# A change to a kernel

A Trainium2 kernel in raw Bass. Each change is traced through the code before it is run; then its result is given, and at the end why.

## The inputs

From the reference program:

~~~python
kernel_name = 'mk_adj_resnorm_d2_adj_r2_eb8da8'
~~~

The reference program's inputs, by name, type and shape:

~~~text
x: float32 [5120, 64]
adj: float32 [5120, 5120]
L0_gnn_W_u: float32 [64, 64]
L0_gnn_diag_u: float32 [2048]
L0_gnn_par_u: float32 [2]
L0_gnn_W_i: float32 [64, 64]
L0_gnn_diag_i: float32 [3072]
L0_gnn_par_i: float32 [2]
L0_gnn_ln_gamma: float32 [64]
L0_gnn_ln_beta: float32 [64]
L1_gnn_weight: float32 [4, 64, 64]
L1_gnn_bias: float32 [64]
~~~

## The kernel

This version passes the check below. Parts that the changes do not touch are left out, as marked.

~~~python
from contextlib import ExitStack
import concourse.bass as bass
from concourse import mybir
F32 = mybir.dt.float32
BF16 = mybir.dt.bfloat16
ALU = mybir.AluOpType
ACT = mybir.ActivationFunctionType
AX = mybir.AxisListType.X
P = 128
H = 64
PH = 2 * H
Q32 = 32
BANK = 512
PW = 256
PB = PW // P
NQ = P // Q32
EPS = 1e-5
RAW = 2
TURNED = 2
MORE_TURNED = 2
AT = 2
SPAN = 2
SLOTS = 4
BESIDE = 2
ACROSS = 3
DMA = 16
def resnorm_chebyshev(nc, x, adj, W_u, diag_u, par_u, W_i, diag_i, par_i, gamma, beta, weight, bias, out):
    N = adj.shape[0]
    NU = diag_u.shape[0]
    NB = N // P
    NG = N // BANK
    NJ = N // PW
    GB = BANK // P
    NS = NG // 2
    SB = 2 * GB
    UB = NU // P
    assert x.shape[1] == H and N % (2 * BANK) == 0 and NU % P == 0 and NG % 2 == 0 and NJ % 2 == 0
    assert (2 * NG) % TURNED == 0 and UB % 2 == 0
    with ExitStack() as ctx:
        def sb(name, shape, dt=F32):
            return ctx.enter_context(nc.sbuf_tensor(name, shape, dt))
        def sem(name):
            return ctx.enter_context(nc.semaphore(name))
        panel_size = NB * PW
        shared = sb("shared", [P, 2 * panel_size + NB * H + PB * SB * P])
        panels = [shared[:, k * panel_size:(k + 1) * panel_size].rearrange("p (b c) -> p b c", c=PW)
                  for k in range(2)]
        at = 2 * panel_size
        e = shared[:, at:at + NB * H].rearrange("p (b f) -> p b f", f=H)
        at += NB * H
        low_turned = shared[:, at:at + PB * SB * P].rearrange("p (cc b r) -> p b cc r", cc=PB, r=P)
        sums1 = shared[:, 0:N]
        sums2 = shared[:, N:2 * N]
        norm_squares = [shared[:, N + n * BANK:N + (n + 1) * BANK] for n in range(NS)]
        norm_terms = [shared[:, N + (NS + n) * BANK:N + (NS + n + 1) * BANK] for n in range(NS)]
        at = 2 * N
        r_start = shared[:, at:at + NB * H].rearrange("p (k f) -> p k f", f=H)
        at += NB * H
        p_turned = shared[0:H, at:at + BANK]
        at += BANK
        o_turned = shared[:, at:at + BANK]
        at += BANK
        terms = sb("terms", [P, NB, 3 * H])
        xq = sb("xq", [P, NB, H])
        tile_size = GB * BANK
        raw_base = sb("raw", [P, 2 * SPAN * tile_size])
        turned_base = sb("turned", [P, TURNED * tile_size])
        raw = [raw_base[:, k * tile_size:(k + 1) * tile_size] for k in range(RAW)]
        turned = [turned_base[:, k * tile_size:(k + 1) * tile_size] for k in range(TURNED)]
        terms_flat = terms.rearrange("p k f -> p (k f)")
        across = terms_flat[:, 0:tile_size].rearrange("p (cc c b i) -> p cc c b i", cc=PB, c=NQ, i=Q32)
        spread = terms_flat[:, tile_size:2 * tile_size].rearrange("p (cc b r) -> p cc b r", cc=PB, r=P)
        pair_size = SPAN * tile_size
        beside = raw_base[:, pair_size:pair_size + tile_size].rearrange("p (cc c b i) -> p cc c b i", cc=PB, c=NQ, i=Q32)
        moved = raw_base[:, pair_size + tile_size:2 * pair_size].rearrange("p (cc b r) -> p cc b r", cc=PB, r=P)
        pairs = [raw_base[:, 0:pair_size], shared[:, at + pair_size:at + 2 * pair_size], shared[:, at:at + pair_size],
                 raw_base[:, pair_size:2 * pair_size]]
        turned += [shared[:, at + 2 * pair_size:at + 2 * pair_size + tile_size],
                   xq.rearrange("p k f -> p (k f)")[:, 0:tile_size]]
        ident = sb("ident", [P, P])
        centres = sb("centres", [P, PH])
        both = sb("both", [P, H])
        zeros = sb("zeros", [P, BANK], BF16)
        t_sum = sb("t_sum", [P, PW])
        t_cols = sb("t_cols", [P, 2, PB * H])
        t_quart = sb("t_quart", [P, GB * H])
        scratch = sb("scratch", [P, 4, BANK])
        at_turned = [scratch[:, 2 + k, :] for k in range(AT)]
        squares = sb("squares", [P, BANK])
        stats = sb("stats", [P, 3, 2 * GB])
        w_pair = sb("w_pair", [P, 2, PH])
        par = sb("par", [P, 4])
        scales = sb("scales", [P, 2])
        diag_rows = sb("diag_rows", [NB, P])
        diag = sb("diag", [P, NB])
        w = sb("w", [P, 4, H])
        w_sums1 = sb("w_sums1", [P, H])
        w_sums2 = sb("w_sums2", [P, H])
        w_sums3 = sb("w_sums3", [P, H])
        w_p = sb("w_p", [H, H])
        rows = sb("rows", [P, 3, H])
        bias_column = sb("bias_column", [P, 1])
        banks = [ctx.enter_context(nc.psum_tensor(f"bank{i}", [P, BANK], F32)) for i in range(8)]
        h_bank = banks[0:NS]
        t_bank = banks[5]
        turn_bank = banks[6:8]
        sum_bank = banks[6:8]
        back_bank = banks[5]
        odd_bank = banks[4]
        first_odd_bank = (banks[4], banks[3])
        pt_bank = banks[4]
        o_bank = banks[3]
        out_bank = banks[1:3]
        consts_loaded = sem("consts_loaded")
        diag_loaded = sem("diag_loaded")
        x_loaded = [sem(f"x_loaded{k}") for k in range(NS)]
        xq_loaded = sem("xq_loaded")
        xq_made = sem("xq_made")
        late_loaded = sem("late_loaded")
        zeroed = sem("zeroed")
        ident_made = sem("ident_made")
        diag_turned = sem("diag_turned")
        x_scaled = sem("x_scaled")
        x_turned = sem("x_turned")
        x_copied = sem("x_copied")
        e_product = sem("e_product")
        e_made = sem("e_made")
        seg_loaded = [[sem(f"seg_loaded{k}_{s}") for s in range(NS)] for k in range(2)]
        seg_done = sem("seg_done")
        at_made = sem("at_made")
        at_copied = sem("at_copied")
        at_used = sem("at_used")
        low_made = sem("low_made")
        low_used = sem("low_used")
        across_made = sem("across_made")
        beside_made = sem("beside_made")
        beside_moved = sem("beside_moved")
        beside_used = sem("beside_used")
        spread_made = sem("spread_made")
        spread_used = sem("spread_used")
        t_summed = sem("t_summed")
        t_copied = sem("t_copied")
        t_combined = sem("t_combined")
        t_ready = sem("t_ready")
        t_quartered = sem("t_quartered")
        h_copied = sem("h_copied")
        h_turned = sem("h_turned")
        y_copied = sem("y_copied")
        normed = sem("normed")
        norm_scaled = sem("norm_scaled")
        norm_squared = sem("norm_squared")
        first_odd_copied = sem("first_odd_copied")
        dve_step = sem("dve_step")
        pool_step = sem("pool_step")
        var_made = sem("var_made")
        root_made = sem("root_made")
        w_cleared = sem("w_cleared")
        raw_loaded = [sem(f"raw_loaded{k}") for k in range(RAW)]
        pair_loaded = [sem(f"pair_loaded{k}") for k in range(SLOTS)]
        tile_turned = sem("tile_turned")
        tile_used = sem("tile_used")
        fold_cleared = sem("fold_cleared")
        odd_copied = sem("odd_copied")
        row_copied = sem("row_copied")
        diag_used = sem("diag_used")
        u_copied = sem("u_copied")
        u_back = sem("u_back")
        u_written = sem("u_written")
        row_kept = sem("row_kept")
        late_diag_kept = sem("late_diag_kept")
        row_back = sem("row_back")
        row_written = sem("row_written")
        weights_made = sem("weights_made")
        xq_step = sem("xq_step")
        pt_turned = sem("pt_turned")
        pt_copied = sem("pt_copied")
        o_summed = sem("o_summed")
        o_copied = sem("o_copied")
        out_summed = sem("out_summed")
        out_taken = sem("out_taken")
        out_made = sem("out_made")
        last_stored = sem("last_stored")
        out_stored = [sem(f"out_stored{k}") for k in range(2)]
        SEGS = [NS - 1 - k for k in range(NS)]
        DOWN = [NG - 1 - k for k in range(NG)]
        TILED = BESIDE
        ITEMS = TILED * PB
        T1 = TILED * NG
        assert TILED == RAW and TILED == NS - 3 and TILED * GB == 2 * ITEMS and ITEMS % AT == 0
        assert NG == 10 and SPAN == 2
        FINISH = 4
        PAIR = 2 * NG
        ROWS2_ORDER = DOWN[1:]
        ROWS3 = [0, 7, 9, 8, 1, 6, 2, 5, 4, 3]
        LOW_BANK = {0: 6, 7: 7, 9: 0, 8: 6, 1: 7, 6: 6, 2: 7, 5: 6, 4: 7, 3: 6}
        UP, DIAG, LOW = range(3)
        LAST_LOW = [(7, 3), None, (7, 2), (7, 1), (7, 0), (9, 0), (8, 3), (8, 2), (8, 1), (8, 0), (1, 0),
                    (6, 2), (6, 1), (6, 0), (2, 0), (5, 2), (5, 1), (5, 0), (4, 1), (4, 0), (3, 1), (3, 0)]
        late = []
        open_diag = None
        for g in ROWS2_ORDER:
            for window in range(NG // SPAN - 1, (g + 1) // SPAN - 1, -1):
                late += [(UP, g, c) for c in (SPAN * window + 1, SPAN * window) if c > g]
                if open_diag is not None:
                    late += [(DIAG, open_diag, open_diag), (LOW, NG - 1, open_diag + 1), (LOW, NG - 1, open_diag)]
                    open_diag = None
            if g % SPAN == 0 and g > 0:
                open_diag = g
        for pair in LAST_LOW:
            late += [(LOW, pair[0], SPAN * pair[1] + 1), (LOW, pair[0], SPAN * pair[1])] if pair else [(LOW, 0, 0)]
        late_tiles = [(g, c) for _, g, c in late]
        up_end = [max(n for n, (kind, row, _) in enumerate(late) if kind == UP and row == g) for g in ROWS2_ORDER]
        low_start = [min(n for n, (kind, row, _) in enumerate(late) if kind == LOW and row == g) for g in ROWS3]
        low_end = [max(n for n, (kind, row, _) in enumerate(late) if kind == LOW and row == g) for g in ROWS3]
        assert low_end == sorted(low_end) and len(late) == NG * NG
        DIAGS = [g for kind, g, _ in late if kind == DIAG]
        needed = [min(n for n, (kind, row, c) in enumerate(late) if c == g and n > up_end[i])
                  for i, g in enumerate(ROWS2_ORDER)]
        write_at = [min(up_end[i] + 4, needed[i]) for i in range(NG - 1)]
        first_rows = [(g, DOWN[k + i]) for k in range(0, NG, 2) for g in range(2) for i in range(2)]
        T2 = T1 + NG * NG
        row_end = {n: T1 + ((n + 1) * NG if n else PAIR - 2) for n in range(NG)}
        ROWS1, ROWS2 = NG, 2 * NG - 1
        for i in range(NG - 1):
            row_end[ROWS1 + i] = T2 + up_end[i] + 1
        for j in range(NG):
            row_end[ROWS2 + j] = T2 + low_end[j] + 1
        def place1(g, c, n):
            return TURNED + g % 2 if g == c else n % TURNED
        def late_place(n):
            place = n % (TURNED + MORE_TURNED)
            if n >= TURNED + MORE_TURNED:
                return place, T2 + n - TURNED - MORE_TURNED
            return place, T2 - TURNED + place if place < TURNED else None
        all_tiles = first_rows + [(g, c) for g in range(2, NG) for c in DOWN] + late_tiles
        loads = []
        load_of = []
        held = {}
        for n, (g, c) in enumerate(all_tiles):
            key = (g, c // SPAN)
            u = held.get(key) if n >= NG * NG else len(loads) - 1
            if loads and u is not None and loads[u][0:2] == key and (n > NG * NG or u == len(loads) - 1):
                loads[u] = (*key, n)
            else:
                loads.append((*key, n))
                u = len(loads) - 1
            if n >= NG * NG:
                held[key] = u
            load_of.append(u)
        assert all(load_of[n] < SLOTS or loads[load_of[n] - SLOTS][2] < n for n in range(len(all_tiles)))
        def free_after(u):
            return T1 + loads[u - SLOTS][2] if u >= SLOTS else (T1 - 1, None, None, None)[u]
        def load_part(queue, u, q):
            g, window, _ = loads[u]
            rows_of = adj.rearrange("(w b g i) n -> w g i b n", b=GB * NQ, g=SPAN, i=Q32)[g // SPAN][g % SPAN]
            at_column = (window * NQ + q) * SPAN * P
            queue.dma_start(pairs[u % SLOTS][Q32 * q:Q32 * (q + 1), :].rearrange("p (b n) -> p b n", b=GB * NQ),
                            rows_of[:, :, at_column:at_column + SPAN * P]).then_inc(pair_loaded[u % SLOTS], DMA)
        def store(queue, n, q, stored):
            queue.dma_start(quarter(out, ROWS3[n], q),
                            by_chunk(scratch[Q32 * q:Q32 * (q + 1), 2 + n % 2, 0:GB * H], H)).then_inc(stored, DMA)
        def by_chunk(a, width):
            return a.rearrange("p (k f) -> p k f", f=width)
        def wide(a, count):
            return a.rearrange("p (k o) -> p k o", o=1).to_broadcast([P, count, H])
        def quarter(a, g, q):
            return a.rearrange("(w q c g j) f -> w g q j c f", q=NQ, c=GB, g=SPAN, j=Q32)[g // SPAN][g % SPAN][q]
        def chunk_order(a):
            return a.rearrange("p (q c j) -> p c q j", q=NQ, j=Q32)
        def split(a):
            return a.rearrange("p (c q j) -> p c q j", q=NQ, j=Q32)
        block = ctx.enter_context(nc.Block())
        @block.sync
        def _(sp):
            sp.dma_start(diag_rows[0:UB, :], diag_u.rearrange("(b p) -> b p", p=P)).then_inc(diag_loaded, DMA)
            sp.dma_start(diag_rows[UB:NB, :], diag_i.rearrange("(b p) -> b p", p=P)).then_inc(diag_loaded, DMA)
            x_rows = x.rearrange("(b p) f -> p b f", p=P)
            for k, s in enumerate(SEGS):
                b = slice(s * SB, (s + 1) * SB)
                sp.dma_start(e[:, b, :], x_rows[:, b, :]).then_inc(x_loaded[k], DMA)
            seg_rows = adj.rearrange("(s b p) c -> s p b c", p=P, b=SB)
            tile_rows = adj.rearrange("(g b i) c -> g i b c", b=BANK // Q32, i=Q32)
            def load_layer0_tile(k, last, column):
                if last is not None:
                    sp.wait_ge(tile_turned, last + 1 + RAW)
                for q in (0, 2, 1, 3):
                    sp.dma_start(raw[k][Q32 * q:Q32 * (q + 1), :].rearrange("p (b c) -> p b c", c=P),
                                 tile_rows[2 * SEGS[k] + 1][:, :, bass.ds(column + P * q, P)])\
                        .then_inc(raw_loaded[k], DMA)
            def load_panel(slot, uses, column, tiles=(), first=False):
                for k, s in enumerate(SEGS):
                    if k < TILED:
                        sp.wait_ge(seg_done, (uses * 2 + slot) * TILED + (k + 1))
                    elif not first:
                        sp.wait_ge({BESIDE: beside_made, ACROSS: across_made}.get(k, low_made), uses * 2 + (slot - 1))
                    sp.dma_start(panels[slot][:, s * SB:(s + 1) * SB, :], seg_rows[s][:, :, bass.ds(column, PW)])\
                        .then_inc(seg_loaded[slot][s], DMA)
                    if k in (1, 3) and k // 2 < len(tiles):
                        load_layer0_tile(*tiles[k // 2])
            load_panel(0, 0, 0, first=True)
            load_panel(1, 0, PW, [(0, None, 0)], first=True)
            with sp.Fori(2, NJ // 2 + 1) as pair:
                end = sp.snap(pair * BANK)
                load_panel(0, pair - 1, end - 2 * PW, [(1, (pair - 1) * TILED - 3, end - 2 * BANK)])
                load_panel(1, pair - 1, end - PW, [(0, (pair - 1) * TILED - TILED, end - BANK)])
            load_layer0_tile(1, T1 - 1 - TILED, (NG - 1) * BANK)
            for u in range(len(loads)):
                if u == 1:
                    sp.wait_ge(at_made, NJ * ITEMS)
                elif u == 2:
                    sp.wait_ge(at_made, NJ * ITEMS)
                    sp.wait_ge(across_made, NJ)
                    sp.wait_ge(beside_made, NJ)
                elif u == 3:
                    sp.wait_ge(beside_used, NJ + 1)
                else:
                    sp.wait_ge(tile_turned, free_after(u) + 1 + RAW)
                for q in (1, 0):
                    load_part(sp, u, q)
            for n in (NG - 2, NG - 1):
                sp.wait_ge(out_made, n + 1)
                for q in range(NQ if n == NG - 2 else NQ // 2):
                    store(sp, n, q, last_stored)
            sp.wait_ge(last_stored, DMA * NQ * 2)
        @block.gpsimd
        def _(pool):
            nc.gpsimd.memset(ident[:, :], 0.0).then_inc(pool_step, 1)
            nc.gpsimd.memset(both[:, :], 0.0).then_inc(pool_step, 1)
            pool.wait_ge(pool_step, 2)
            nc.gpsimd.affine_select(out=ident[:, :], in_=ident[:, :], compare_op=ALU.not_equal, fill=1.0,
                                    base=0, pattern=[[-1, P]], channel_multiplier=1).then_inc(ident_made, 1)
            nc.gpsimd.affine_select(out=both[:, :], in_=both[:, :], compare_op=ALU.not_equal, fill=1.0,
                                    base=0, pattern=[[-1, H]], channel_multiplier=1).then_inc(pool_step, 1)
            pool.wait_ge(pool_step, 3)
            nc.gpsimd.affine_select(out=both[:, :], in_=both[:, :], compare_op=ALU.not_equal, fill=1.0,
                                    base=-H, pattern=[[-1, H]], channel_multiplier=1).then_inc(ident_made, 1)
            nc.gpsimd.memset(zeros[:, :], 0.0).then_inc(zeroed, 1)
            pool.sem_inc(beside_moved, 1)
            def move_beside(j):
                pool.wait_ge(beside_made, j)
                pool.wait_ge(beside_used, j)
                for q in range(NQ):
                    for c in range(NQ):
                        last = nc.gpsimd.tensor_copy(moved[Q32 * c:Q32 * (c + 1), :, :, Q32 * q:Q32 * (q + 1)],
                                                     beside[Q32 * q:Q32 * (q + 1), :, c, :, :])
                last.then_inc(beside_moved, 1)
                pool.wait_ge(beside_moved, j + 1)
            pool.wait_ge(zeroed, 1)
            pool.wait_ge(ident_made, 2)
            move_beside(1)
            pool.wait_ge(t_ready, 1)
            for k, a in enumerate((gamma, beta, bias)):
                pool.dma_start(rows[:, k, :], a.rearrange("(o f) -> o f", o=1).to_broadcast([P, H]))\
                    .then_inc(late_loaded, DMA)
            for k in range(2):
                pool.dma_start(w[H * k:H * (k + 1), :, :], weight.rearrange("k i o -> i k o"))\
                    .then_inc(late_loaded, DMA)
            for j in range(2, NQ + 2):
                move_beside(j)
                for g in range(NG):
                    q = j - 2
                    pool.dma_start(xq[Q32 * q:Q32 * (q + 1), g * GB:(g + 1) * GB, :], quarter(x, g, q))\
                        .then_inc(xq_loaded, DMA)
            move_beside(NQ + 2)
            pool.wait_ge(late_loaded, DMA * 5)
            pool.wait_ge(xq_loaded, DMA * NG * NQ)
            for half in range(2):
                move_beside(NQ + 3 + half)
                part = xq[:, half * NB // 2:(half + 1) * NB // 2, :]
                nc.gpsimd.tensor_tensor(out=part, in0=part, in1=part, op=ALU.add).then_inc(pool_step, 1)
                pool.wait_ge(pool_step, 4 + half)
            for half in range(2):
                move_beside(NQ + 5 + half)
                part = xq[:, half * NB // 2:(half + 1) * NB // 2, :]
                nc.gpsimd.tensor_tensor(out=part, in0=part, in1=rows[:, 1:2, :].to_broadcast([P, NB // 2, H]),
                                        op=ALU.add).then_inc(xq_made, 1)
                pool.wait_ge(xq_made, half + 1)
            for j in range(NQ + 7, NJ + 1):
                move_beside(j)
            pool.wait_ge(tile_used, TURNED + T1)
            pool.wait_ge(spread_used, NJ + 1)
            nc.gpsimd.memset(terms[:, :, H:3 * H], 0.0).then_inc(zeroed, 1)
            nc.gpsimd.memset(scratch[0:H, 2:4, :], 0.0).then_inc(zeroed, 1)
            for n in range(1, NS):
                y, sq = by_chunk(norm_terms[n], H), by_chunk(squares[:, :], H)
                k = slice(2 * SEGS[n] * GB, 2 * (SEGS[n] + 1) * GB)
                pool.wait_ge(norm_scaled, n)
                nc.gpsimd.tensor_tensor(out=y, in0=y, in1=xq[:, k, :], op=ALU.add).then_inc(pool_step, 1)
                pool.wait_ge(pool_step, 5 + n)
                nc.gpsimd.tensor_tensor(out=sq, in0=y, in1=y, op=ALU.mult).then_inc(norm_squared, 1)
            for n in range(NG - 2):
                pool.wait_ge(out_made, n + 1)
                for q in range(NQ):
                    store(pool, n, q, out_stored[n % 2])
            for k in range(2):
                pool.wait_ge(out_stored[k], DMA * NQ * (NG // 2 - 1))
        @block.vector
        def _(dve):
            steps = [0]
            def chain(instruction):
                steps[0] += 1
                instruction.then_inc(dve_step, 1)
                dve.wait_ge(dve_step, steps[0])
            roots = [0]
            def remove_mean(a, count):
                mean = stats[:, 0, 0:count]
                chain(nc.vector.tensor_reduce(out=mean, in_=a, axis=AX, op=ALU.add))
                chain(nc.vector.tensor_scalar(mean, mean, 1.0 / H, None, ALU.mult))
                chain(nc.vector.tensor_tensor(a, a, wide(mean, count), ALU.subtract))
            def variance(squares_of, count):
                var = stats[:, 0, 0:count]
                chain(nc.vector.tensor_reduce(out=var, in_=squares_of, axis=AX, op=ALU.add))
                nc.vector.tensor_scalar(var, var, 1.0 / H, EPS, ALU.mult, ALU.add).then_inc(var_made, 1)
            def inverse_root(count):
                inv = stats[:, 2, 0:count]
                roots[0] += 1
                dve.wait_ge(root_made, roots[0])
                chain(nc.vector.reciprocal(inv, stats[:, 1, 0:count]))
                return wide(inv, count)
# ... lines 420 to 432 left out
            for n, s in enumerate(SEGS):
                b = slice(s * SB, (s + 1) * SB)
                dve.wait_ge(e_product, n + 1)
                nc.vector.tensor_tensor(e[:, b, :], by_chunk(banks[n % 2][:, :], H), e[:, b, :], ALU.add)\
                    .then_inc(e_made, 1)
            def turn_pair_tile(n, place, last):
                u = load_of[n]
                dve.wait_ge(pair_loaded[u % SLOTS], DMA * NQ * (u // SLOTS + 1))
                if last is not None:
                    dve.wait_ge(tile_used, last + 1 + TURNED)
                part_of = pairs[u % SLOTS].rearrange("p (b c g i) -> p g b c i", c=GB, g=SPAN, i=Q32)
                nc.vector.transpose(turned[place].rearrange("p (c b i) -> p b c i", c=GB, i=Q32),
                                    part_of[:, all_tiles[n][1] % SPAN]).then_inc(tile_turned, 1)
            def turn_tile(slot, loads, place, last):
                dve.wait_ge(raw_loaded[slot], loads)
                if last is not None:
                    dve.wait_ge(tile_used, last + 1 + TURNED)
                nc.vector.transpose(turned[place].rearrange("p (c b i) -> p b c i", c=GB, i=Q32),
                                    raw[slot].rearrange("p (b c i) -> p b c i", c=GB, i=Q32))\
                    .then_inc(tile_turned, 1)
            def turn_low(slot, j, quadrants=range(NQ)):
                if 0 in quadrants:
                    dve.wait_ge(low_used, j)
                low = panels[slot][:, SEGS[-1] * SB:(SEGS[-1] + 1) * SB, :].rearrange("p b (cc c) -> p b cc c", c=P)
                for q in quadrants:
                    for c in range(NQ):
                        last = nc.vector.transpose(
                            low_turned[Q32 * c:Q32 * (c + 1), :, :, Q32 * q:Q32 * (q + 1)],
                            low[Q32 * q:Q32 * (q + 1), :, :, Q32 * c:Q32 * (c + 1)])
                if NQ - 1 in quadrants:
                    last.then_inc(low_made, 1)
            def turn_across(slot, j):
                dve.wait_ge(spread_made, j)
                segment = panels[slot][:, SEGS[ACROSS] * SB:(SEGS[ACROSS] + 1) * SB, :]
                nc.vector.transpose(across.rearrange("p cc c b i -> p b (cc c) i"),
                                    segment.rearrange("p b (c i) -> p b c i", i=Q32)).then_inc(across_made, 1)
            def turn_beside(slot, j):
                dve.wait_ge(beside_moved, j)
                segment = panels[slot][:, SEGS[BESIDE] * SB:(SEGS[BESIDE] + 1) * SB, :]
                nc.vector.transpose(beside.rearrange("p cc c b i -> p b (cc c) i"),
                                    segment.rearrange("p b (c i) -> p b c i", i=Q32)).then_inc(beside_made, 1)
            def quarter_t(m):
                for q in range(NQ):
                    for c in range(GB):
                        last = nc.vector.tensor_copy(t_quart[Q32 * q:Q32 * (q + 1), c * H:(c + 1) * H],
                                                     t_cols[Q32 * c:Q32 * (c + 1), q // PB, q % PB * H:(q % PB + 1) * H])
                last.then_inc(t_quartered, 1)
            def center_xq(g):
                part = xq[:, bass.ds(g * GB, GB), :]
                mean = stats[:, 0, 0:GB]
                dve.wait_ge(xq_made, 2)
                nc.vector.tensor_reduce(out=mean, in_=part, axis=AX, op=ALU.add).then_inc(xq_step, 1)
                dve.wait_ge(xq_step, g * 3 + 1)
                nc.vector.tensor_scalar(mean, mean, 1.0 / H, None, ALU.mult).then_inc(xq_step, 1)
                dve.wait_ge(xq_step, g * 3 + 2)
                nc.vector.tensor_tensor(part, part, wide(mean, GB), ALU.subtract).then_inc(xq_step, 1)
                dve.wait_ge(xq_step, g * 3 + 3)
            def beside_panel(slot, j, m):
                dve.wait_ge(t_ready, j)
                if m is not None:
                    quarter_t(m)
                turn_beside(slot, j)
                turn_across(slot, j)
                turn_low(slot, j)
            def turn_first_tiles(group):
                turn_tile(0, group * (DMA * NQ) + DMA * NQ, 0, group * TILED - TILED)
            def turn_last_tile(group):
                turn_tile(1, group * (DMA * NQ) + DMA * NQ, 1, group * TILED - 1)
            def beside_group(m, beside=lambda: None):
                beside_panel(1, m * 2 + 2, m)
                turn_last_tile(m)
                beside()
                beside_panel(0, m * 2 + 3, None)
                turn_first_tiles(m + 1)
# ... lines 507 to 531 left out
                def center_two():
                    for k in range(2):
                        center_xq(m * 2 + (k - 2 * (NG - 1 - NG // 2)))
# ... lines 535 to 566 left out
            def sweep1_tile(n, g, c):
                if g == c and g >= 2:
                    dve.wait_ge(diag_used, g - 1)
                turn_pair_tile(n, place1(g, c, n), T1 + n - TURNED)
            steps_left = [(n, step) for n in range(NS) for step in range(5)]
            def norm_steps(count):
                for _ in range(count):
                    norm_step(*steps_left.pop(0))
# ... lines 575 to 584 left out
            def write_q(g):
                dve.wait_ge(row_back, g + 1)
                nc.vector.tensor_copy(terms[:, g * GB:(g + 1) * GB, H:2 * H], by_chunk(back_bank[:, :], PH)[:, :, 0:H])\
                    .then_inc(row_written, 1)
            def write_u(g):
                dve.wait_ge(u_back, g + 1)
                k = slice(g * GB, (g + 1) * GB)
                nc.vector.scalar_tensor_tensor(out=terms[:, k, 2 * H:3 * H] if g == NG - 1 else r_start[:, k, :],
                                               in0=by_chunk(back_bank[:, :], PH)[:, :, H:PH], scalar=2.0,
                                               in1=terms[:, k, 0:H], op0=ALU.mult, op1=ALU.subtract)\
                    .then_inc(u_written, 1)
            def write_r(n, g):
                dve.wait_ge(row_back, n + 1)
                k = slice(g * GB, (g + 1) * GB)
                nc.vector.scalar_tensor_tensor(out=terms[:, k, 2 * H:3 * H], in0=by_chunk(back_bank[:, 0:GB * H], H),
                                               scalar=2.0, in1=r_start[:, k, :], op0=ALU.mult, op1=ALU.add)\
                    .then_inc(row_written, 1)
# ... lines 602 to 611 left out
            def late_tile(n):
                place, last = late_place(n)
                if last is None and place >= TURNED:
                    dve.wait_ge(diag_used, NG - TURNED + 1 + place - TURNED)
                turn_pair_tile(NG * NG + n, place, last)
            def finish(n):
                y, sq = by_chunk(scratch[:, 2 + n % 2, 0:GB * H], H), by_chunk(squares[:, 0:GB * H], H)
                if n >= 2:
                    dve.wait_ge(out_stored[n % 2], DMA * NQ * (n // 2))
                dve.wait_ge(out_summed, n + 1)
                nc.vector.tensor_copy(y, by_chunk(out_bank[n % 2][:, 0:GB * H], H)).then_inc(out_taken, 1)
                dve.wait_ge(out_taken, n + 1)
                chain(nc.vector.tensor_tensor(sq, y, y, ALU.mult))
                variance(sq, GB)
                nc.vector.tensor_tensor(y, y, inverse_root(GB), ALU.mult).then_inc(out_made, 1)
            for n in range(len(late)):
                late_tile(n)
                if n == TURNED - 1:
# ... lines 630 to 637 left out
            for j in range(NG):
                if low_end[j] + 1 + FINISH >= len(late):
                    finish(j)
        @block.scalar
        def _(act):
# ... lines 643 to 657 left out
            def copy_turned(i, before):
                act.wait_ge(at_made, before + (i + 1))
                act.wait_ge(at_used, before + (i + 1))
                nc.scalar.copy(at_turned[i % AT], turn_bank[i % 2][:, :]).then_inc(at_copied, 1)
            def spread_across(j, first, end):
                if first == 0:
                    act.wait_ge(across_made, j)
                    act.wait_ge(spread_used, j)
                for block in range(first, end):
                    q, c = block // NQ, block % NQ
                    last = nc.scalar.copy(spread[Q32 * c:Q32 * (c + 1), :, :, Q32 * q:Q32 * (q + 1)],
                                          across[Q32 * q:Q32 * (q + 1), :, c, :, :])
                if end == NQ * NQ:
                    last.then_inc(spread_made, 1)
            def keep_t(slot, j):
                act.wait_ge(t_summed, j + 1)
                nc.scalar.copy(t_sum[:, :], t_bank[:, 0:PW]).then_inc(t_copied, 1)
                act.wait_ge(t_combined, j + 1)
                nc.scalar.copy(t_cols[:, slot, :], t_bank[:, PW:PW + PB * H]).then_inc(t_ready, 1)
            def layer0_panel(slot, j):
                for i in range(ITEMS):
                    copy_turned(i, (j - 1) * ITEMS)
                    if i == ITEMS - 2:
                        spread_across(j, 0, 3)
                spread_across(j, 3, NQ * NQ)
                keep_t(slot, j)
# ... lines 684 to 690 left out
            def take_h(n, s):
# ... lines 692 to 701 left out
                for g in range(SPAN):
                    last = nc.scalar.copy(scratch[:, n % 2, g * PW:(g + 1) * PW]
                                          .rearrange("p (c q i) -> p c q i", c=GB, q=2), rows_of[:, g])
                last.then_inc(h_copied, 1)
            def take_y(n, s):
                act.wait_ge(h_turned, n + 1)
                for g, bank in enumerate((h_bank[s], t_bank)):
                    part = slice(g * PW, (g + 1) * PW)
                    nc.scalar.activation(by_chunk(norm_squares[n][:, part], H), by_chunk(bank[:, :], PH)[:, :, 0:H],
                                         ACT.Square)
                    last = nc.scalar.copy(by_chunk(norm_terms[n][:, part], H), by_chunk(bank[:, :], PH)[:, :, H:PH])
                last.then_inc(y_copied, 1)
            def root(n, count):
                act.wait_ge(var_made, n + 1)
                nc.scalar.activation(stats[:, 1, 0:count], stats[:, 0, 0:count], ACT.Sqrt).then_inc(root_made, 1)
# ... lines 717 to 732 left out
            def load_through(used):
                while issued[0] < len(loads) and loads[issued[0] - SLOTS][2] <= used:
                    load_next()
# ... lines 736 to 764 left out
            def take_up(i, g):
                n, part = ROWS1 + i, slice(0, H) if g in DIAGS else slice(0, P)
                load_through(row_end[n] - T1)
                act.wait_ge(tile_used, TURNED + row_end[n])
                nc.scalar.copy(split(scratch[part, i % 2, :]), chunk_order(sum_bank[i % 2][part, :]))\
                    .then_inc(row_copied, 1)
                act.wait_ge(row_copied, n + 1)
                nc.scalar.copy(sums2[part, g * BANK:(g + 1) * BANK], scratch[part, i % 2, :]).then_inc(row_kept, 1)
            def take_late_diag(n, g):
                load_through(NG * NG + n + 1)
                act.wait_ge(tile_used, TURNED + T2 + n + 1)
                nc.scalar.copy(split(sums2[H:P, g * BANK:(g + 1) * BANK]),
                               chunk_order(sum_bank[ROWS2_ORDER.index(g) % 2][H:P, :])).then_inc(late_diag_kept, 1)
            def take_low(j):
                n = ROWS2 + j
                load_through(row_end[n] - T1)
                act.wait_ge(tile_used, TURNED + row_end[n])
                nc.scalar.copy(split(scratch[:, n % 2, :]), chunk_order(banks[LOW_BANK[ROWS3[j]]][:, :]))\
                    .then_inc(row_copied, 1)
            def take_q(g, parity):
                load_through(row_end[g] - T1)
                act.wait_ge(tile_used, TURNED + row_end[g])
                nc.scalar.copy(split(scratch[0:H, parity, :]), chunk_order(sum_bank[parity][0:H, :]))\
                    .then_inc(row_copied, 1)
                act.wait_ge(row_copied, g + 1)
                nc.scalar.copy(sums1[0:H, g * BANK:(g + 1) * BANK], scratch[0:H, parity, :]).then_inc(row_kept, 1)
            def take_u(g, parity):
                act.wait_ge(diag_used, g + 1)
                nc.scalar.copy(split(scratch[H:P, parity, :]), chunk_order(sum_bank[parity][H:P, :]))\
                    .then_inc(u_copied, 1)
                act.wait_ge(u_copied, g + 1)
                nc.scalar.copy(sums1[H:P, g * BANK:(g + 1) * BANK], scratch[H:P, parity, :]).then_inc(row_kept, 1)
# ... lines 797 to 812 left out
            def take_p(i):
                act.wait_ge(pt_turned, i + 1)
                nc.scalar.copy(p_turned, pt_bank[0:H, :]).then_inc(pt_copied, 1)
            def take_output(i):
                act.wait_ge(o_summed, 2 * (i + 1))
                nc.scalar.activation(o_turned, o_bank[:, :], ACT.Identity, bias=bias_column[:, :]).then_inc(o_copied, 1)
            for n, (kind, g, c) in enumerate(late):
                if n - 1 in low_end:
                    load_through(NG * NG + n + 1)
                    take_p(low_end.index(n - 1))
                    take_output(low_end.index(n - 1))
                if n == len(late) - 2:
                    take_p(NG - 1)
                if n in up_end:
# ... lines 827 to 841 left out
        def _(pe):
# ... lines 843 to 851 left out
            def turn_x(n, s):
                pe.wait_ge(x_scaled, n + 1)
                if n >= 2:
                    pe.wait_ge(x_copied, n - 1)
                for c in range(SB // 2):
                    b = s * SB + 2 * c
                    last = nc.tensor.transpose(turn_bank[n % 2][:, c * P:(c + 1) * P],
                                               xq[:, b:b + 2, :].rearrange("p k f -> p (k f)"), ident[:, :])
                last.then_inc(x_turned, 1)
            def multiply_x(n, s):
                pe.wait_ge(x_copied, n + 1)
                if n >= 2:
                    pe.wait_ge(e_made, n - 1)
                for c in range(SB // 2):
                    items = int(s * SB + 2 * c >= UB)
                    last = nc.tensor.matmul(banks[n % 2][:, c * PH:(c + 1) * PH], scratch[:, n % 2, c * P:(c + 1) * P],
                                            w_pair[:, items, :], start=True, stop=True)
                last.then_inc(e_product, 1)
# ... lines 870 to 874 left out
            def add_t(slot, k, half, half_count, signal=None):
                s = SEGS[k]
                last = None
                for b in range(half * SB // half_count, (half + 1) * SB // half_count):
                    odd = b % 2
                    if last and signal:
                        last.then_inc(signal, 1)
                        signal = None
                    last = nc.tensor.matmul(t_bank[H * odd:H * (odd + 1), 0:PW], e[:, s * SB + b, :],
                                            panels[slot][:, s * SB + b, :], start=(k == 0 and b < 2),
                                            stop=(k == NS - 1 and b >= SB - 2))
                return last
            UNITS = [(k, cc) for k in range(NS) for cc in range(PB)]
            def turn_blocks(slot, k, cc, before):
                i = k * PB + cc
                pe.wait_ge(at_copied, before + (i + 1))
                for b in range(GB):
                    last = nc.tensor.transpose(turn_bank[i % 2][:, b * P:(b + 1) * P],
                                               panels[slot][:, SEGS[k] * SB + b, cc * P:(cc + 1) * P], ident[:, :])
                last.then_inc(at_made, 1)
            def add_h(slot, k, cc, before, stop):
                i = k * PB + cc
                pe.wait_ge(at_copied, before + (i + 3))
                nc.tensor.matmul(h_bank[SEGS[k]][0:H, :], t_cols[:, slot, cc * H:(cc + 1) * H], at_turned[i % AT],
                                 start=False, stop=stop, skip_group_check=True).then_inc(at_used, 1)
            def add_h_low(slot, cc, j, stop):
                if cc == 0:
                    pe.wait_ge(low_made, j)
                for gg in range(2):
                    last = nc.tensor.matmul(h_bank[SEGS[-1]][H * gg:H * (gg + 1), :],
                                            t_cols[:, slot, cc * H:(cc + 1) * H],
                                            low_turned[:, gg * GB:(gg + 1) * GB, cc, :],
                                            start=False, stop=stop, skip_group_check=True)
                if cc == PB - 1:
                    last.then_inc(low_used, 1)
            def add_h_spread(slot, cc, j, stop):
                if cc == 0:
                    pe.wait_ge(spread_made, j + 1)
                for gg in range(2):
                    last = nc.tensor.matmul(h_bank[SEGS[ACROSS]][H * gg:H * (gg + 1), :],
                                            t_cols[:, slot, cc * H:(cc + 1) * H],
                                            spread[:, cc, gg * GB:(gg + 1) * GB, :],
                                            start=False, stop=stop, skip_group_check=True)
                if cc == PB - 1:
                    last.then_inc(spread_used, 1)
            def add_h_moved(slot, cc, j, stop):
                if cc == 0:
                    pe.wait_ge(beside_moved, j + 1)
                for gg in range(2):
                    last = nc.tensor.matmul(h_bank[SEGS[BESIDE]][H * gg:H * (gg + 1), :],
                                            t_cols[:, slot, cc * H:(cc + 1) * H],
                                            moved[:, cc, gg * GB:(gg + 1) * GB, :],
                                            start=False, stop=stop, skip_group_check=True)
                if cc == PB - 1:
                    last.then_inc(beside_used, 1)
            def add_h_tile(k, c, t, stop):
                if c == 0:
                    pe.wait_ge(tile_turned, t + (1 + RAW))
                last = nc.tensor.matmul(h_bank[SEGS[k]][H:P, :], t_quart[:, c * H:(c + 1) * H],
                                        turned[k][:, c * BANK:(c + 1) * BANK],
                                        start=False, stop=stop, skip_group_check=True)
                if c == GB - 1:
                    last.then_inc(tile_used, 1)
            def combine_t(j):
                pe.wait_ge(t_copied, j + 1)
                for cc in range(PB):
                    last = nc.tensor.matmul(t_bank[:, PW + cc * H:PW + (cc + 1) * H], t_sum[:, cc * P:(cc + 1) * P],
                                            both[:, :], start=True, stop=True)
                last.then_inc(t_combined, 1)
            def layer0_panel(slot, j, loads, group=None):
                before = (j - 1) * ITEMS
                def add_piece(piece):
                    if group is not None and 0 <= piece < ITEMS:
                        if slot == 0 and piece == 0:
                            pe.wait_ge(t_quartered, group + 1)
                        add_h_tile(slot, piece, group * TILED + slot, False)
# ... lines 951 to 984 left out
            def turn_h(n, s):
                pe.wait_ge(h_copied, n + 1)
                if n >= 1:
                    pe.wait_ge(y_copied, n)
                for g, bank in enumerate((h_bank[s], t_bank)):
                    for c in range(GB):
                        for half in (slice(0, H), slice(H, P)):
                            last = nc.tensor.matmul(bank[half, c * P:(c + 1) * P],
                                                    scratch[half, n % 2, (g * GB + c) * H:(g * GB + c + 1) * H],
                                                    centres[half, :], start=True, stop=True)
                last.then_inc(h_turned, 1)
# ... lines 996 to 1018 left out
            def add_tile(t, place, c, parity, first, last_tile, columns, middle=None):
                pe.wait_ge(tile_turned, t + 1 + RAW)
                for i in range(GB):
                    if i == GB // 2 and middle:
                        middle()
                    last = nc.tensor.matmul(sum_bank[parity][:, :], terms[:, c * GB + i, columns],
                                            turned[place][:, i * BANK:(i + 1) * BANK],
                                            start=(first and i == 0), stop=(last_tile and i == GB - 1),
                                            skip_group_check=True)
                last.then_inc(tile_used, 1)
            def add_tile_halves(t, place, c, bank, first, last_tile, middle=None, odd_first=False):
                pe.wait_ge(tile_turned, t + 1 + RAW)
                for i in range(GB):
                    if i == GB // 2 and middle:
                        middle()
                    odd = i % 2
                    last = nc.tensor.matmul(bank[H * odd:H * (odd + 1), :], terms[:, c * GB + i, 2 * H:3 * H],
                                            turned[place][:, i * BANK:(i + 1) * BANK],
                                            start=(first and i < 2 or odd_first and i == 1),
                                            stop=(last_tile and i >= GB - 2), skip_group_check=True)
                last.then_inc(tile_used, 1)
# ... lines 1040 to 1054 left out
            def turn_row(n, parity, width):
                pe.wait_ge(row_copied, n + 1)
                for c in range(GB):
                    last = nc.tensor.transpose(back_bank[:, c * width:(c + 1) * width],
                                               scratch[0:width, parity, c * P:(c + 1) * P], ident[0:width, 0:width])
                last.then_inc(row_back, 1)
            def add_diag(g, i):
                last = nc.tensor.matmul(sum_bank[g % 2][H:P, :], terms[:, g * GB + i, H:2 * H],
                                        turned[place1(g, g, 0)][:, i * BANK:(i + 1) * BANK], start=False,
                                        stop=(i == GB - 1), skip_group_check=True)
                if i == GB - 1:
                    last.then_inc(diag_used, 1)
            def turn_u(g):
                pe.wait_ge(u_copied, g + 1)
                for c in range(GB):
                    last = nc.tensor.transpose(back_bank[:, c * P:(c + 1) * P], scratch[:, g % 2, c * P:(c + 1) * P],
                                               ident[:, :])
                last.then_inc(u_back, 1)
# ... lines 1073 to 1085 left out
            def fold(row, parity):
                pe.wait_ge(odd_copied, row - 1)
                pe.wait_ge(fold_cleared, 1)
                nc.tensor.matmul(sum_bank[parity][0:H, :], both[:, :], squares[:, :], start=False, stop=False,
                                 skip_group_check=True)
# ... lines 1091 to 1116 left out
            def turn_q(g):
                if g >= 1:
                    pe.wait_ge(u_written, g)
                turn_row(g, g % 2, PH)
            def first_fold(g):
                pe.wait_ge(first_odd_copied, g + 1)
                pe.wait_ge(zeroed, 3)
                nc.tensor.matmul(sum_bank[g][0:H, :], both[:, :], scratch[:, 2 + g, :], start=False, stop=False,
                                 skip_group_check=True)
# ... lines 1126 to 1150 left out
            def turn_p(i, g):
                if i == 0:
                    pe.wait_ge(row_copied, ROWS2 + 1)
                for c in range(GB):
                    last = nc.tensor.transpose(pt_bank[0:H, c * P:(c + 1) * P], terms[:, g * GB + c, 0:H], ident[:, :])
                last.then_inc(pt_turned, 1)
            def output_sums(i, g):
                at = slice(g * BANK, (g + 1) * BANK)
                pe.wait_ge(row_kept, 2 * NG + NG - 1)
                pe.wait_ge(late_diag_kept, len(DIAGS))
                if i:
                    pe.wait_ge(o_copied, i)
                nc.tensor.matmul(o_bank[0:H, :], w_sums1[:, :], sums1[:, at], start=True, stop=False)
                if g < NG - 1:
                    nc.tensor.matmul(o_bank[H:PH, :], w_sums2[:, :], sums2[:, at], start=True, stop=False)
            def output_row(i):
                pe.wait_ge(row_copied, ROWS2 + i + 1)
                nc.tensor.matmul(o_bank[0:H, :], w_sums3[:, :], scratch[:, (ROWS2 + i) % 2, :], start=False, stop=True)\
                    .then_inc(o_summed, 1)
            def output_p(i, g):
                pe.wait_ge(pt_copied, i + 1)
                nc.tensor.matmul(o_bank[H:PH, :], w_p[:, :], p_turned, start=(g == NG - 1), stop=True)\
                    .then_inc(o_summed, 1)
            def turn_output(i):
                pe.wait_ge(o_copied, i + 1)
                if i >= 2:
                    pe.wait_ge(out_taken, i - 1)
                for c in range(GB):
                    last = nc.tensor.matmul(out_bank[i % 2][:, c * H:(c + 1) * H], o_turned[:, c * P:(c + 1) * P],
                                            both[:, :], start=True, stop=True)
                last.then_inc(out_summed, 1)
            def between(n):
                if n - 1 in up_end:
                    i = up_end.index(n - 1)
                    turn_row(ROWS1 + i, i % 2, H)
                if n - 1 in low_end:
                    turn_p(low_end.index(n - 1), ROWS3[low_end.index(n - 1)])
                if n == len(late) - 2:
                    turn_p(NG - 1, ROWS3[-1])
                if n == len(late) - 1:
                    output_sums(NG - 1, ROWS3[-1])
                    output_p(NG - 1, ROWS3[-1])
            for n, (kind, g, c) in enumerate(late):
                t, place = T2 + n, late_place(n)[0]
                middle = lambda: between(n)
# ... lines 1196 to 1204 left out
                elif kind == DIAG:
                    i = ROWS2_ORDER.index(g)
                    pe.wait_ge(row_written, ROWS1 + i + 1)
                    _, row, low_c = late[n + 1]
                    assert row == NG - 1 and low_c == g + 1
                    add_diag_and_low(t, (place, late_place(n + 1)[0]), g, i % 2, low_c, banks[LOW_BANK[row]],
                                     n + 1 in low_start, middle)
                elif kind == LOW and n and late[n - 1][0] == DIAG:
                    continue
                else:
                    j = ROWS3.index(g)
                    if c < NG - 1:
                        pe.wait_ge(row_written, ROWS1 + ROWS2_ORDER.index(c) + 1)
                    add_tile_halves(t, place, c, banks[LOW_BANK[g]], n == low_start[j], n == low_end[j], middle,
                                    n == low_start[j] + 1 and g == NG - 1)
                if n - 2 in low_end:
                    turn_output(low_end.index(n - 2))
                if n - 1 in low_end:
                    j = low_end.index(n - 1)
                    output_sums(j, ROWS3[j])
                    output_row(j)
                    output_p(j, ROWS3[j])
            output_row(NG - 1)
            turn_output(NG - 1)
_INS = ["x", "adj", "L0_gnn_W_u", "L0_gnn_diag_u", "L0_gnn_par_u", "L0_gnn_W_i", "L0_gnn_diag_i", "L0_gnn_par_i",
        "L0_gnn_ln_gamma", "L0_gnn_ln_beta", "L1_gnn_weight", "L1_gnn_bias"]
def kernel(**inputs):
# ... lines 1232 to 1236 left out
    for name in _INS:
        a = _np.ascontiguousarray(inputs[name])
        arrays[f"in_{name}"] = a
        args.append(nc.dram_tensor(f"in_{name}", a.shape, mybir.dt.from_np(a.dtype), kind="ExternalInput").ap())
    shape = inputs["x"].shape
    args.append(nc.dram_tensor("out_0", shape, F32, kind="ExternalOutput").ap())
# ... lines 1243 to 1246 left out
~~~

## The check

Each version is built for the chip and then run in the instruction-level simulator with its race detector on. The run must end, and the outputs must be finite and agree with the reference within bounds. A version can fail by a data race, a semaphore race, a deadlock, NaN or inf, wrong values, a read of memory that it has not written, or a refusal by the build. The simulator fills memory that was never written with NaN and refuses most reads of bytes that still belong to an earlier tile.

## Change 1, to the kernel above

~~~diff
--- before.py
+++ after.py
@@ -110,7 +110,7 @@
         first_odd_bank = (banks[4], banks[3])
         pt_bank = banks[4]
         o_bank = banks[3]
-        out_bank = banks[1:3]
+        out_bank = [banks[1][:, k * PW:(k + 1) * PW] for k in range(2)]
         consts_loaded = sem("consts_loaded")
         diag_loaded = sem("diag_loaded")
         x_loaded = [sem(f"x_loaded{k}") for k in range(NS)]
@@ -191,11 +191,11 @@
         FINISH = 4
         PAIR = 2 * NG
         ROWS2_ORDER = DOWN[1:]
-        ROWS3 = [0, 7, 9, 8, 1, 6, 2, 5, 4, 3]
-        LOW_BANK = {0: 6, 7: 7, 9: 0, 8: 6, 1: 7, 6: 6, 2: 7, 5: 6, 4: 7, 3: 6}
+        ROWS3 = [0, 9, 6, 8, 1, 5, 2, 4, 3, 7]
+        LOW_BANK = {6: 7, 0: 6, 9: 0, 8: 2, 5: 7, 1: 6, 2: 6, 4: 7, 3: 6, 7: 7}
         UP, DIAG, LOW = range(3)
-        LAST_LOW = [(7, 3), None, (7, 2), (7, 1), (7, 0), (9, 0), (8, 3), (8, 2), (8, 1), (8, 0), (1, 0),
-                    (6, 2), (6, 1), (6, 0), (2, 0), (5, 2), (5, 1), (5, 0), (4, 1), (4, 0), (3, 1), (3, 0)]
+        LAST_LOW = [(6, 2), None, (6, 1), (9, 0), (6, 0), (8, 0), (5, 2), (1, 0), (5, 1), (5, 0), (2, 0), (4, 1), (4, 0),
+                    (3, 1), (3, 0), (7, 3), (7, 2), (7, 1), (7, 0)]
         late = []
         open_diag = None
         for g in ROWS2_ORDER:
@@ -203,6 +203,8 @@
                 late += [(UP, g, c) for c in (SPAN * window + 1, SPAN * window) if c > g]
                 if open_diag is not None:
                     late += [(DIAG, open_diag, open_diag), (LOW, NG - 1, open_diag + 1), (LOW, NG - 1, open_diag)]
+                    if open_diag < NG - 2:
+                        late += [(LOW, NG - 2, open_diag + 1), (LOW, NG - 2, open_diag)]
                     open_diag = None
             if g % SPAN == 0 and g > 0:
                 open_diag = g
~~~

### Trace

1. The hunks.
- Hunk 1: `out_bank` becomes columns 0:256 and 256:512 of `banks[1]`; `banks[2]` is freed. It touches `turn_output`, `finish`, `out_summed`, `out_taken`.
- Hunk 2: new `ROWS3`, `LOW_BANK` (row 8 takes `banks[2]`) and `LAST_LOW`. It touches `late`, `low_start`, `low_end`, `loads` and the asserts.
- Hunk 3: row 8 gets two LOW tiles after each diagonal with `open_diag < 8`.

2. Positions in `late`. UP rows 8..0 give 45 tiles.
- 0: U(8,9). 1-2: U7, then 3: D8, 4-5: L9. 6-8: U6.
- 9-10: U5, 11: D6, 12-13: L9(7,6), 14-15: L8(7,6), 16-17: U5. 18-22: U4.
- 23-24: U3, 25: D4, 26-27: L9, 28-29: L8, 30-33: U3. 34-40: U2.
- 41-42: U1, 43: D2, 44-45: L9, 46-47: L8, 48-53: U1. 54-62: U0.
- `LAST_LOW`: 18 pairs and one single make 37 tiles, 63..99. The total is 100.

3. `LAST_LOW` by hand. (6,2) 63-64; L(0,0) 65; (6,1) 66-67; (9,0) 68-69; (6,0) 70-71; (8,0) 72-73; (5,2) 74-75; (1,0) 76-77; (5,1),(5,0) 78-81; (2,0) 82-83; row 4 84-87; row 3 88-91; row 7 92-99.
In `ROWS3` order `low_end` = [65, 69, 71, 73, 77, 81, 83, 87, 91, 99], which is sorted, so the assert holds. Row 8 covers columns 7..0. Its diagonal comes from D8, since 8 is in `DIAGS`.

4. Do LOW rows clash in a bank? Bank 7: row 6 63-71, row 5 74-81, row 4 84-87, row 7 92-99. Bank 6: row 0 65, row 1 76-77, row 2 82-83, row 3 88-91. Bank 0: row 9 4-69. Bank 2: row 8 14-73. The spans within each bank are disjoint. UP row 1 (i=7) leaves bank 7 at 53, and row 0 (i=8) leaves bank 6 at 62. Row 8 starts at 14 with `first` true, so `start=(first and i < 2 ...)` opens both halves of bank 2. Whether earlier users of `banks[2]` as `h_bank[2]` are finished is decided in lines left out.

5. The `loads` assert. The `held` map reuses an old load of the same key. L8 keys are (8,3),(8,2),(8,1),(8,0), each new and each used on two adjacent tiles. The assert needs `loads[u - SLOTS][2] < n`. The longest hold is a diagonal: key (6,3), loaded for U(6,7) at 8, is last read by D6 at 11. The following loads are (5,4) at 9, (9,3) at 12, (8,3) at 14 and (5,3) at 16, the last in the same slot, and 11 < 16. For D4, key (4,2) is last read at 25 and its slot is reused at 30. The assert is met.

6. The output bank. `turn_output(i)` writes `out_bank[i % 2][:, c * H:(c + 1) * H]` on all 128 partitions, which is 256 fp32 columns and fits the half. It waits on `o_copied >= i + 1` and, for i ≥ 2, `out_taken >= i - 1`. `finish(n)` waits on `out_summed >= n + 1`, reads `out_bank[n % 2][:, 0:GB * H]` on VectorE and increments `out_taken`. Each matmul has `start=True, stop=True`, and the Trainium skill, "PSUM — Partial Sum Buffer", states that this clears bits and not data, so the other half's values survive.

7. Is `finish(n)`'s read ordered against `turn_output(n+1)`'s write, now in the same bank? The same page states that a TensorE write and a VectorE read in one bank and quadrant collide even at disjoint columns. `turn_output(1)` skips the `out_taken` wait, because i < 2. `turn_output(n+1)` waits for `out_taken >= n`, which covers only `finish(0..n-1)`. From TensorE, `finish(n)` waits for `out_summed >= n + 1` only. No direct edge joins the two.

8. An indirect edge? TensorE issues `turn_output(j)` after tile `low_end[j] + 2`: j=0 after 67, j=1 after 71, j=2 after 73, j=3 after 75. The VectorE placement of most `finish` calls is in lines 630-637, left out. The printed tail condition `low_end[j] + 1 + FINISH >= len(late)` places it 5 tiles past `low_end`, so `finish(1)` falls near 74. TensorE's `tile_turned` wait for tile 73 covers only VectorE work up to that tile. `turn_output(2)` after 73 is therefore not behind `finish(1)`. `late_tile(74)` waits on `tile_used` for tile 70 only, so `finish(1)` is not behind `turn_output(2)` either. The pair (2,3), after 75 against about 76, has the same gap. For j=0, `finish(0)` near 70 precedes the turning of tile 71, which may order that one pair.

9. The remaining places. `take_low` reuses `scratch[:, n % 2]` while rows 9, 6 and 8 now end two tiles apart. The calls of `take_low` lie in lines 827-841, left out, and no judgement is made on that reuse. A cycle of waits is not visible: `turn_output(3)` after 75 needs `out_taken >= 2`, which `finish(1)` gives after needing only `turn_output(1)`.

10. Weighing. The counts and asserts hold, and the LOW bank spans are disjoint. The one fault the printed lines show is a TensorE write into one half of `banks[1]` unordered against a VectorE read of the other half, first at `turn_output(2)` against `finish(1)`. The missing order does not depend on timing, although the exact `finish` position is inferred from the tail condition. The forecast is a PSUM bank conflict reported as a data race.

Verdict before the run: it fails with a data race (chance of passing: 22 in 100).

### Result

The version failed with a data race.

~~~text
PsumBankConflict: PSUM bank conflict (core 0): PE WRITE(bank1) and the earlier DVE READ(bank1) both use PSUM bank 1, partitions 0-31, and nothing orders them: the earlier instruction is DVE instruction #864 and engine PE is only synchronized with DVE instructions through #862.
Prior Instruction I-2114 : DVE TensorCopy wait:S[out_summed]>=2 out=[dt.float32@scratch_set+1536:[[2048, 128], [1, 256]]] in=[dt.float32@bank1_set+256:[[512, 128], [1, 256]]]  update:S[out_taken]++1
Current Instruction I-4921 :  PE Matmult wait:S[out_taken]>=1 out=[dt.float32@bank1_set:[[512, 128], [1, 64]]] in=[dt.float32@both_set:[[64, 128], [1, 64]], dt.float32@shared_set+13312:[[25088, 128], [1, 128]]] start_tensor_calc=True stop_tensor_calc=True tile_size=(128, 128) tile_position=(0, 0) 
  Fil
~~~

## Trying a fix

Steps 7 and 8 found it: PE I-4921, shown with the wait `out_taken`>=1, is `turn_output(2)` writing bank 1 columns 0:64, and DVE I-2114, behind `out_summed`>=2, is `finish(1)` reading from column 256. The two output slots need separate banks. `banks[5]` serves: its last reader precedes tile 65's `row_written` wait.

~~~diff
--- before.py
+++ after.py
@@ -111,5 +111,5 @@
         pt_bank = banks[4]
         o_bank = banks[3]
-        out_bank = [banks[1][:, k * PW:(k + 1) * PW] for k in range(2)]
+        out_bank = (banks[1], banks[5])
         consts_loaded = sem("consts_loaded")
         diag_loaded = sem("diag_loaded")
~~~

With a bank per parity, the wait for `out_taken` >= i - 1 again covers the last read of the slot's bank. The last `turn_row` into `back_bank` comes in tile 63, and tile 65 waits on `row_written` after its copy, before `turn_output(1)` follows tile 71. `banks[2]` stays with row 8 and no wait is added, so no new cycle arises. The risk is a left-out use of bank 5 or a fault hidden in the later LOW rows. Chance of passing: 87 in 100.

The patched version passed the check.

The run confirms that the patch cures the fault in the simulator; it was not run on a chip. `out_taken >= i - 1` again covers the last read of the bank being written, so no wait is added. The patch gives up packing both outputs into one bank and shares `back_bank`, but leaves `banks[2]` to row 8. The run passed hunks 2 and 3 and the patched `out_bank` line together and proves none alone. That no left-out line uses bank 5 in a way that clashes rests on that run, not on the printed lines. The other place to mend would be the wait in `turn_output`: `out_taken >= i` for every i of at least 1 would order each write behind the read of the neighbouring half. That was not run.

## Why change 1 failed

The deciding rule, in the Trainium skill, "PSUM — Partial Sum Buffer", is that two engines in one bank and quadrant collide even at disjoint columns. Before the change `banks[1:3]` put neighbouring outputs in different banks, so the wait that frees slot i-2 sufficed.

On a chip, overlapping accesses would raise `PSUM_COLLISION` and mostly give wrong reads, according to that page. Whether the timing overlaps there is not run.

The trace in hindsight. Steps 7 and 8 decide the case and hold: step 7 found the missing order, and step 8 named the pair that was reported. Step 8 inferred the placement of `finish(1)` near tile 74 from the tail condition, because the calls are left out; the message fits that inference. That the second pair was reported first suggests that `finish(0)` was ordered before `turn_output(1)`, as step 8 allowed. The patched version keeps row 8 in `banks[2]` and the `scratch` reuse, so the doubts of steps 4 and 9 raise nothing in the check.

To carry over. When two alternating PSUM slots are packed into halves of one bank, check each slot's write against the other slot's read, because a wait that frees slot i-2 does not by itself order the read of slot i-1 in the same bank and quadrant.
